# A change to a kernel

A Trainium2 kernel in Tile for eight cores. Each change is traced through the code before it is run; then its result is given, and at the end why.

## The inputs

From the reference program:

~~~python
kernel_name = 'mk_seq_postln_d1_jaxref_r8_ed8a14'
~~~

The reference program's inputs, by name, type and shape, before any split over the cores:

~~~text
L0_attn_hidden_states: bfloat16 [2, 1024, 512]
L0_attn_Wq: bfloat16 [4096, 512]
L0_attn_Wk: bfloat16 [1024, 512]
L0_attn_Wv: bfloat16 [1024, 512]
L0_attn_Wo: bfloat16 [512, 4096]
L0_ffn_W_base: bfloat16 [512, 512]
L0_ffn_b_base: bfloat16 [512]
L0_ffn_W_router: bfloat16 [8, 512]
L0_ffn_b_router: bfloat16 [8]
L0_ffn_lora_A: bfloat16 [8, 512, 16]
L0_ffn_lora_B: bfloat16 [8, 16, 512]
~~~

## The kernel

This version passes the check below.

~~~python
import numpy as np
import ml_dtypes
import concourse.tile as tile
from concourse import mybir
from concourse.bass import MemoryType
from concourse.libnrt import ArmIdentity
from concourse.replica_groups import get_dma_mask_from_physical
BF = mybir.dt.bfloat16
F32 = mybir.dt.float32
FH = mybir.dt.float16
ACTF = mybir.ActivationFunctionType
ALU = mybir.AluOpType
AX = mybir.AxisListType
P = 128
S = 1024
E = 512
D = 128
NH = 8
NKV = 2
EPS = 1e-5
MASKED = -3e38
L_TINY, L_LOW, L_HIGH = 1e-36, 1e-30, 1e34
GROUPS = [list(range(8))]
def input_shard_spec():
    g = ("core_b", "hbm")
    return {
        "L0_attn_hidden_states": ("core_a", None, None),
        "L0_attn_Wq": (g, None),
        "L0_attn_Wk": (g, None),
        "L0_attn_Wv": (g, None),
        "L0_attn_Wo": (None, g),
    }
def _segments(t):
    q0 = 4 * t
    qs = range(q0, q0 + 4)
    up = [(q + 1, q) for q in qs if q + 1 <= 7]
    lo = [(q - 1, q) for q in qs if q - 1 >= 0]
    rest = {}
    for kb in range(8):
        rest[kb] = [q for q in qs if abs(q - kb) >= 2]
    full, small = (up, lo) if len(up) == 4 else (lo, up)
    by = {n: [k for k in range(8) if len(rest[k]) == n] for n in (1, 2, 3, 4)}
    one = list(by[1])
    k = one.pop()
    banks = [[(kk, q, 1) for kk, q in small] + [(k, rest[k][0], 1)],
             [(kk, rest[kk][0], 2) for kk in by[2]],
             [(kk, q, 1) for kk, q in full]]
    k3 = by[3][0]
    k1 = one.pop()
    banks.append([(k3, rest[k3][0], 3), (k1, rest[k1][0], 1)])
    for kk in by[4]:
        banks.append([(kk, rest[kk][0], 4)])
    where, out = {}, []
    for i, bank in enumerate(banks):
        c = 512 * i
        pieces = []
        for kk, q, n in bank:
            pieces.append((kk, q, n, c))
            for m in range(n):
                where[(kk, q + m)] = c + 128 * m
            c += 128 * n
        assert c == 512 * (i + 1)
        out.append(pieces)
    fullcols, smallcols = (1024, 512), (0, 384)
    masks = {"up": fullcols if full is up else smallcols, "lo": smallcols if full is up else fullcols}
    return out, where, masks
def _consts():
    f = 1.0 / 10000.0 ** (np.arange(0, D, 2, dtype=np.float32) / D)
    ang = np.arange(S, dtype=np.float32)[None, :] * f[:, None]
    cos = np.concatenate([np.cos(ang), np.cos(ang)], 0)
    sin = np.concatenate([np.sin(ang), -np.sin(ang)], 0)
    ident = np.eye(P, dtype=np.float32)
    sel = np.zeros((P, 4, P), np.float32)
    for r in range(8):
        for a in range(16):
            for j in range(4):
                sel[16 * r + a, j, 64 * (r // 4) + 4 * a + j] = 1.0
    small = np.concatenate([ident, 0.25 * ident, sel.reshape(P, 512)], 1)
    return small.astype(ml_dtypes.bfloat16), np.concatenate([cos, sin], 1).astype(np.float16)
def kernel(tc, ins, outs):
    nc = tc.nc
    out = outs[0]
    X, Wq, Wk, Wv, Wo = (ins["L0_attn_" + n] for n in ("hidden_states", "Wq", "Wk", "Wv", "Wo"))
    Wb, bb, Wr, br, LA, LB = (ins["L0_ffn_" + n] for n in ("W_base", "b_base", "W_router", "b_router", "lora_A", "lora_B"))
    small_np, trig_np = _consts()
    smallD = nc.inline_tensor(small_np, name="small_consts")
    trigD = nc.inline_tensor(trig_np, name="trig_consts")
    from contextlib import ExitStack
    with ExitStack() as st:
        cp = st.enter_context(tc.tile_pool(name="const", bufs=1))
        wp = st.enter_context(tc.tile_pool(name="work", bufs=2))
        pp = st.enter_context(tc.tile_pool(name="probs", bufs=2))
        rp = st.enter_context(tc.tile_pool(name="rope", bufs=3))
        dp = st.enter_context(tc.tile_pool(name="dram", bufs=2, space=MemoryType.DRAM))
        ps_s = st.enter_context(tc.psum_pool(name="ps_s", bufs=2))
        ps_o = st.enter_context(tc.psum_pool(name="ps_o", bufs=2))
        ps_m = st.enter_context(tc.psum_pool(name="ps_m", bufs=2))
        small = cp.tile([P, 768], BF, name="small")
        trig = cp.tile([P, 2, S], FH, name="trig")
        xn = cp.tile([P, 8, E], BF, name="xn")
        wk = cp.tile([P, E], BF, name="wk")
        wv = cp.tile([P, 2, E], BF, name="wv")
        wq = cp.tile([P, E], BF, name="wq")
        wr = cp.tile([8, E], BF, name="wr")
        xr = cp.tile([P, 8, E], BF, name="xr")
        rl = cp.tile([P, 4, 136], BF, name="rl")
        lb = cp.tile([P, E], BF, name="lb")
        bbt = cp.tile([P, E], BF, name="bbt")
        brt = cp.tile([P, 8], BF, name="brt")
        xv = X.rearrange("o (b p) e -> p (o b) e", p=P)
        dma = nc.sync.dma_start
        trv = trigD[:, :].rearrange("p (a s) -> p a s", a=2)
        zq = cp.tile([P, 8, 16, 32], BF, name="zq")
        zo = cp.tile([P, 8, 16, 32], BF, name="zo")
        wbn, zb = xn[:, 0:4, :], xn[:, 4:8, :].rearrange("p n (i c) -> p n i c", c=32)
        wbD = dp.tile([E, E], BF, name="wbD")
        dma(out=small[:, 0:128], in_=smallD[:, 0:128])
        dma(out=xn[:, 0:1, :], in_=xv[:, 0:1, :])
        dma(out=xn[:, 1:2, :], in_=xv[:, 1:2, :])
        dma(out=xn[:, 2:4, :], in_=xv[:, 2:4, :])
        dma(out=wk[:], in_=Wk[0:128, :])
        dma(out=wq[:], in_=Wq[0:128, :])
        dma(out=xn[:, 4:6, :], in_=xv[:, 4:6, :])
        dma(out=xn[:, 6:8, :], in_=xv[:, 6:8, :])
        dma(out=trig[:, :, 0:512], in_=trv[:, :, 0:512])
        dma(out=wv[:], in_=Wv.rearrange("(b p) e -> p b e", p=P))
        dma(out=trig[:, :, 512:1024], in_=trv[:, :, 512:1024])
        def strips(dst, src, n):
            with nc.allow_non_contiguous_dma(reason="64-byte runs, off the critical path"):
                for j in range(4):
                    v = src.rearrange("(i r) (n j c) -> j r n i c", r=32, j=4, c=32)[j]
                    if n is None:
                        dma(out=dst[32 * j:32 * j + 32].rearrange("r (n i) c -> r n i c", n=4), in_=v)
                    else:
                        dma(out=dst[32 * j:32 * j + 32], in_=v[:, n])
        strips(zq[:, 1], Wq[128:256, :], None)
        strips(zq[:, 2], Wq[256:384, :], None)
        strips(zq[:, 0], Wk[128:256, :], None)
        dma(out=small[:, 128:768], in_=smallD[:, 128:768])
        for h in range(3, 8):
            strips(zq[:, h], Wq[128 * h:128 * h + 128, :], None)
        dma(out=wr[:], in_=Wr[:, :])
        dma(out=lb[:], in_=LB.rearrange("e r o -> (e r) o"))
        dma(out=bbt[:], in_=bb.rearrange("(o e) -> o e", o=1).to_broadcast([P, E]))
        dma(out=brt[:], in_=br.rearrange("(o e) -> o e", o=1).to_broadcast([P, 8]))
        with nc.allow_non_contiguous_dma(reason="lora A rows are 32 bytes"):
            for c in range(4):
                dma(out=rl[:, c, 8:136].rearrange("p (e r) -> p e r", e=8),
                    in_=LA[:, 128 * c:128 * (c + 1), :].rearrange("e p r -> p e r"))
        for t in range(2):
            dma(out=xr[:, 4 * t:4 * t + 4, :].rearrange("m j e -> m (j e)"), in_=X[0, 512 * t:512 * t + 512, :].rearrange("(m j) e -> m (j e)", j=4))
        for n in range(4):
            strips(zo[:, n], Wo, n)
        ident, qident = small[:, 0:128], small[:, 128:256]
        esel = [small[:, 256 + 128 * j:384 + 128 * j] for j in range(4)]
        cos, sin = trig[:, 0, :], trig[:, 1, :]
        ones = cp.tile([P, P], BF, name="ones")
        nc.vector.memset(ones[:], 1.0)
        ones32 = cp.tile([P, P], F32, name="ones32")
        nc.vector.memset(ones32[:], 1.0)
        invk = cp.tile([P, 8], F32, name="invk")
        for k in range(8):
            nc.gpsimd.memset(invk[:, k:k + 1], 1.0 / (k + 1))
        eps = cp.tile([P, 1], F32, name="eps")
        nc.vector.memset(eps[:], EPS)
        avg = cp.tile([P, P], BF, name="avg")
        nc.gpsimd.memset(avg[:], 1.0 / E)
        nc.scalar.preload_act_table_set("natural_log_exp_and_others")
        zero8 = cp.tile([P, 8], F32, name="zero8")
        nc.gpsimd.memset(zero8[:], 0.0)
        xT = cp.tile([P, 4, S], BF, name="xT")
        wkT = cp.tile([P, 2, 4, 128], BF, name="wkT")
        wvT = cp.tile([P, 4, 256], BF, name="wvT")
        wqT = cp.tile([P, 8, 4, 128], BF, name="wqT")
        woT = cp.tile([P, 8, E], BF, name="woT")
        wbT = cp.tile([P, 4, E], BF, name="wbT")
        kT = cp.tile([P, 2, S], FH, name="kT")
        vx = cp.tile([P, 8, 2, 130], BF, name="vx")
        nc.gpsimd.memset(vx[:, :, :, 128:129], 1.0)
        def act_copy(dst, src):
            nc.scalar.copy(dst, src)
        def dve_copy(dst, src):
            nc.vector.tensor_copy(dst, src)
        def x_transpose(b, n, copy, pool, tag):
            pt = pool.tile([P, 4, n * 128], BF, tag=tag, name="ptx0")
            for i in range(n):
                for c in range(4):
                    nc.tensor.transpose(pt[:, c, 128 * i:128 * i + 128], xn[:, b + i, 128 * c:128 * c + 128], ident)
            copy(xT[:, :, 128 * b:128 * (b + n)], pt[:])
        def keep_warm(pool, tag, n):
            scratch = pool.tile([P, 128], F32, tag=tag, name="scratch")
            for _ in range(n):
                nc.tensor.matmul(scratch[:], lhsT=ones[:], rhs=ones[:], start=True, stop=True)
        def w_transpose(dst, src, copy, pool=None, tag="m"):
            pt = (pool or ps_m).tile([P, 4, 128], BF, tag=tag, name="ptw")
            for c in range(4):
                nc.tensor.transpose(pt[:, c, :], src[:, 128 * c:128 * c + 128], ident)
            copy(dst, pt[:])
        def wv_transpose():
            pt = ps_m.tile([P, 4, 256], BF, tag="m", name="ptv")
            for b in range(2):
                for c in range(4):
                    nc.tensor.transpose(pt[:, c, 128 * b:128 * b + 128], wv[:, b, 128 * c:128 * c + 128], ident)
            act_copy(wvT[:], pt[:])
        def block_transpose(dst, z):
            nc.vector.transpose(dst, z)
        def rope(dst, src_ps, t0, n, eng=None, late=False):
            raw = rp.tile([P, n], FH, tag="raw", name="raw")
            nc.scalar.copy(raw[:], src_ps)
            def rotate():
                m2 = rp.tile([P, n], FH, tag="m2", name="m2")
                nc.vector.tensor_mul(m2[0:64, :], raw[64:128, :], sin[64:128, t0:t0 + n])
                nc.vector.tensor_mul(m2[64:128, :], raw[0:64, :], sin[0:64, t0:t0 + n])
                m1 = rp.tile([P, n], FH, tag="m1", name="m1")
                (eng or nc.gpsimd).tensor_mul(m1[:], raw[:], cos[:, t0:t0 + n])
                nc.vector.tensor_add(dst, m1[:], m2[:])
            if late:
                return rotate
            rotate()
        def k_proj(kv, t, eng=None, late=False):
            kp = ps_m.tile([P, 512], F32, tag="m", name="kp")
            for c in range(4):
                nc.tensor.matmul(kp[:], lhsT=wkT[:, kv, c, :], rhs=xT[:, c, 512 * t:512 * t + 512], start=c == 0, stop=c == 3)
            return rope(kT[:, kv, 512 * t:512 * t + 512], kp[:], 512 * t, 512, eng, late)
        def v_proj(b, copy):
            vp = ps_o.tile([P, 2, 256], F32, tag="o", name="vp")
            for i in range(2):
                for c in range(4):
                    nc.tensor.matmul(vp[:, i, :], lhsT=xT[:, c, 128 * (b + i):128 * (b + i) + 128], rhs=wvT[:, c, :], start=c == 0, stop=c == 3)
            copy(vx[:, b:b + 2, :, 0:128], vp[:].rearrange("p b (k d) -> p b k d", k=2))
        units = [(t, h) for t in range(2) for h in range(NH)]
        NU = len(units)
        qTs, prs, ons, attnT = {}, {}, {}, {}
        for t in range(2):
            attnT[t] = wp.tile([P, NH, 512], BF, tag="attnT", name="attnT")
        def q_proj(u):
            t, h = units[u]
            qp = ps_m.tile([P, 512], F32, tag="m", name="qp")
            for c in range(4):
                nc.tensor.matmul(qp[:], lhsT=wqT[:, h, c, :], rhs=xT[:, c, 512 * t:512 * t + 512], start=c == 0, stop=c == 3)
            qTs[u] = rp.tile([P, 512], FH, tag="qT", name="qT")
            rope(qTs[u][:], qp[:], 512 * t, 512)
        lall = cp.tile([P, 2, NH, 4], F32, name="lall")
        SCALE = float(1.0 / np.sqrt(D))
        plans = [_segments(t) for t in range(2)]
        nbias = cp.tile([P, 1], F32, name="nbias")
        sq = cp.tile([P, 2], F32, name="sq")
        def stand_in_sums():
            for i, src in enumerate((qTs[0][:, 0:256], kT[:, 0, 0:256])):
                nc.vector.tensor_reduce(sq[:, i:i + 1], src, axis=AX.X, op=ALU.add, apply_absolute_value=True)
        def stand_in():
            sps = ps_m.tile([P, 2], F32, tag="m", name="sps")
            nc.tensor.matmul(sps[:], lhsT=ones32[:], rhs=sq[:], start=True, stop=True)
            sqs = cp.tile([P, 2], F32, name="sqs")
            nc.vector.tensor_copy(sqs[:], sps[:])
            nc.vector.tensor_scalar(nbias[:], sqs[:, 0:1], sqs[:, 1:2], -6.2 * np.pi / 2 / (256.0 * P) ** 2, op0=ALU.mult, op1=ALU.mult)
        sps_tiles = {}
        def s_mm(u, g):
            t, h = units[u]
            banks, where, masks = plans[t]
            if g == 0:
                prs[u] = pp.tile([P, 3584], BF, tag="pr", name="pr")
            bs = banks[2 * g:2 * g + 2]
            sp = ps_s.tile([P, 1024], F32, tag="s", name="sp")
            for pieces in bs:
                for kb, q, n, c in pieces:
                    o = c - 1024 * g
                    nc.tensor.matmul(sp[:, o:o + 128 * n], lhsT=kT[:, h // 4, 128 * kb:128 * kb + 128],
                                     rhs=qTs[u][:, 128 * (q - 4 * t):128 * (q - 4 * t + n)], start=True, stop=True)
            sps_tiles[u, g] = (sp, 512 * len(bs))
        def s_exp(u, g):
            t, h = units[u]
            masks = plans[t][2]
            pr = prs[u]
            sp, w = sps_tiles.pop((u, g))
            nc.scalar.activation(pr[:, 1024 * g:1024 * g + w], sp[:, 0:w], ACTF.Exp, bias=nbias[:], scale=SCALE)
            for kind, sgn in (("up", 1), ("lo", -1)):
                c0, w0 = masks[kind]
                if c0 // 1024 == g:
                    v = pr[:, c0:c0 + w0].rearrange("p (n q) -> p n q", q=128)
                    nc.gpsimd.affine_select(out=v, in_=v, pattern=[[0, w0 // 128], [-sgn, 128]], compare_op=ALU.is_ge, fill=0.0, base=0, channel_multiplier=sgn)
        def s_group(u, g):
            s_mm(u, g)
            s_exp(u, g)
        ops = {}
        def av(u, j):
            t, h = units[u]
            where = plans[t][1]
            if j % 2 == 0:
                ops[u] = ps_o.tile([P, 2, 130], F32, tag="o", name="op")
            if j == 0:
                ons[u] = rp.tile([P, 4, 128], BF, tag="on", name="on")
            op_ = ops[u]
            q = 4 * t + j
            kbs = sorted((kb for kb in range(8) if kb != q), key=lambda kb: (abs(kb - q) == 1, where[(kb, q)]))
            for i, kb in enumerate(kbs):
                c = where[(kb, q)]
                nc.tensor.matmul(op_[:, j % 2, 0:129], lhsT=prs[u][:, c:c + 128], rhs=vx[:, kb, h // 4, 0:129], start=i == 0, stop=i == 6)
            if j % 2:
                l = lall[:, t, h, j - 1:j + 1]
                nc.vector.tensor_scalar(l, op_[:, :, 128], L_TINY, None, op0=ALU.max)
                r = rp.tile([P, 2], F32, tag="r", name="r")
                nc.vector.reciprocal(r[:], l)
                on, src, rb = ons[u][:, j - 1:j + 1, :], op_[:, :, 0:128], r[:].unsqueeze(2)
                if u < NU - 2:
                    on = ons[u][:].rearrange("p j d -> p (j d)").rearrange("p (d j r) -> p j d r", d=4, j=4)[:, j - 1:j + 1]
                    src, rb = src.rearrange("p j (r d) -> p j d r", d=4), rb.unsqueeze(3)
                nc.vector.tensor_tensor(on, src, rb.to_broadcast(list(src.shape)), op=ALU.mult)
        def t_attn(u, j0=0, n=4):
            t, h = units[u]
            if u < NU - 2:
                z = rp.tile([P, 512], BF, tag="z", name="z")
                block_transpose(z[:], ons[u][:].rearrange("p j d -> p (j d)"))
                zd = dp.tile([32, 16, 4, 32], BF, tag="zd", name="zd")
                with nc.allow_non_contiguous_dma(reason="64-byte runs, off the critical path"):
                    for g in range(4):
                        nc.sync.dma_start(out=zd[:, :, g, :], in_=z[32 * g:32 * g + 32, :].rearrange("r (n q) -> r n q", n=16))
                return lambda: nc.sync.dma_start(out=attnT[t][:, h, :], in_=zd[:].rearrange("r (d j) g q -> (r d) (j g q)", d=4))
            pt = ps_m.tile([P, n, 128], BF, tag="m", name="pta")
            for i in range(n):
                nc.tensor.transpose(pt[:, i, :], ons[u][:, j0 + i, :], ident)
            nc.vector.tensor_copy(attnT[t][:, h, 128 * j0:128 * (j0 + n)], pt[:].rearrange("p n q -> p (n q)"))
        recv, ys = {}, {}
        def wo_mm(t, j, yp, hs, first, resid=True):
            if first:
                nc.tensor.matmul(yp, lhsT=qident, rhs=xr[:, 4 * t + j, :], start=True, stop=False)
            for h in hs:
                nc.tensor.matmul(yp, lhsT=attnT[t][:, h, j:512:4], rhs=woT[:, h, :], start=h == 0 and not resid, stop=h == NH - 1)
        def add_residual(t, j, yp):
            nc.vector.scalar_tensor_tensor(ys[t][:, j, :], in0=xr[:, 4 * t + j, :], scalar=0.25, in1=yp, op0=ALU.mult, op1=ALU.add)
        def wo_block(t, j):
            if j == 0:
                ys[t] = wp.tile([P, 4, E], BF, tag="ys", name="ys")
            yp = ps_m.tile([P, E], F32, tag="m", name="yp")
            wo_mm(t, j, yp[:], range(NH), False, False)
            add_residual(t, j, yp[:])
        def exchange(t, pieces=1):
            rc = wp.tile([P, 4, E], BF, tag="recv", name="rc")
            n = 4 // pieces
            parts = [slice(n * i, n * i + n) for i in range(pieces)]
            with tc.collective(replica_groups=GROUPS, shared_outs=[rc[:, p] for p in parts], sems=pieces) as cc:
                incs = [cc.remote_dma_broadcast_einops(rc[:, p], ys[t][:, p], remote_sem=sem, rearrange="R (S a) j e -> S (R a) j e")
                        for sem, p in zip(cc.sems, parts)]
                for sem, inc, p in zip(cc.sems, incs, parts):
                    cc.wait_inc(sem, inc, acquire=[rc[:, p]])
            recv[t] = rc
        def center_base(b):
            wc = wp.tile([P, E], BF, tag="wc", name="wc")
            ws = wp.tile([P, 8], F32, tag="ws", name="ws")
            nc.vector.bn_stats(ws[:, 0:6], wbn[:, b, :])
            nc.vector.bn_aggr(ws[:, 6:8], ws[:, 0:6])
            nc.vector.tensor_scalar(wc[:], wbn[:, b, :], ws[:, 6:7], None, op0=ALU.subtract)
            stores.append(lambda: nc.sync.dma_start(out=wbD[128 * b:128 * b + 128, :], in_=wc[:]))
        def center(w, lo, hi):
            mp = ps_m.tile([P, hi - lo], F32, tag="m", name="mp")
            for c in range(4):
                nc.tensor.matmul(mp[:], lhsT=avg[:], rhs=w[:, c, lo:hi], start=c == 0, stop=c == 3)
            nc.vector.tensor_tensor(w[:, :, lo:hi], w[:, :, lo:hi], mp[:].unsqueeze(1).to_broadcast([P, 4, hi - lo]), op=ALU.subtract)
        def gather_to_root(t, oh):
            ov = out[:, 512 * t:512 * t + 512, :].rearrange("b (s p) e -> b p s e", p=64)
            near = wp.tile([P, 3, 2, 256], BF, tag="near", name="near", bufs=1)
            far = wp.tile([P, 4, 2, 256], BF, tag="far", name="far", bufs=1)
            arms = [ArmIdentity(k, n=128) for k in range(128)]
            with tc.collective(replica_groups=GROUPS, shared_outs=[near[:], far[:]], sems=2, stream=1) as cc:
                for arm in tc.SwitchCoreId([mybir.EngineType.Pool, mybir.EngineType.SP, mybir.EngineType.Activation], n=128):
                    rank = arm.logical % 8
                    chip = {a.logical % 8: a.pa for a in arms if a.logical // 8 == arm.logical // 8}
                    mask = {r: get_dma_mask_from_physical(chip[r].phys, chip[0].phys) for r in range(1, 8)}
                    if rank:
                        for i in range(2):
                            dst, sem = (near[:, rank - 1, i, :], cc.sems[0]) if rank < 4 else (far[:, rank - 4, i, :], cc.sems[1])
                            cc.remote_dma(dst, oh[i][:], remote_sem=sem, pid=chip[0].pnc, routing_id=chip[0].rid, dma_engine_mask=mask[rank])
                        continue
                    queues = (nc.sync, nc.scalar)
                    for i in range(2):
                        queues[i].dma_start(out=ov[:, :, 0, 256 * i:256 * i + 256], in_=oh[i][:])
                    cc.wait_entry_barrier(synchronizes=[near[:], far[:]])
                    for buf, sem, r0, n in ((near, cc.sems[0], 1, 3), (far, cc.sems[1], 4, 4)):
                        cc.wait_inc(sem, 2 * sum(mask[r0 + i].bit_count() for i in range(n)), acquire=[buf[:]])
                        for b in range(2):
                            queues[b].dma_start(out=ov[b, :, r0:r0 + n, :],
                                                in_=buf[64 * b:64 * b + 64, :, :, :].rearrange("p g i e -> p g (i e)"))
        def ffn(t, last=False):
            rc = recv[t]
            halves = ((0, 256), (256, 512)) if last else ((0, 512),)
            hps = [(ps_s if last else ps_m).tile([P, hi - lo], F32, tag="s" if last else "m", name="hp") for lo, hi in halves]
            pt = ps_m.tile([P, 4, 128], F32, tag="m", name="ptx")
            for js in ((0,), (1,), (2,), (3,)) if last else (range(4),):
                for hp, (lo, hi) in zip(hps, halves):
                    for j in js:
                        nc.tensor.matmul(hp[:], lhsT=esel[j], rhs=rc[:, j, lo:hi], start=j == 0, stop=j == 3)
                for c in range(4):
                    for j in js:
                        cols = [v.rearrange("p (b k) -> p b k", b=2)[:, :, j:64:4] for v in (pt[:, c, :], esel[j])]
                        nc.tensor.matmul(cols[0], lhsT=rc[:, j, 128 * c:128 * c + 128], rhs=cols[1], start=True, stop=True)
            stats = wp.tile([P, 2, 6], F32, tag="st", name="stats")
            for i, hp in enumerate(hps):
                nc.vector.bn_stats(stats[:, i, :], hp[:])
            mv = wp.tile([P, 2], F32, tag="mv", name="mv")
            nc.vector.bn_aggr(mv[:], stats[:, 0:len(halves), :])
            hT = wp.tile([P, 4, 128], BF, tag="hT", name="hT")
            nc.scalar.copy(hT[:], pt[:])
            lv = wp.tile([P, 3], F32, tag="lv", name="lv")
            nc.scalar.activation(lv[:, 0:1], mv[:, 1:2], ACTF.Ln, bias=eps[:])
            nc.scalar.activation(lv[:, 1:2], lv[:, 0:1], ACTF.Exp, scale=-0.5)
            if not last:
                hb = wp.tile([P, E], BF, tag="hb", name="hb", bufs=1)
                nc.scalar.copy(hb[:], hps[0][:])
            yield
            bps = []
            def base(stage):
                for i, (lo, hi) in enumerate(halves):
                    if stage == 0:
                        bps.append(ps_o.tile([P, hi - lo], F32, tag="o", name="bp"))
                    bp = bps[i]
                    if stage == 0:
                        for j in range(4 if last else 1):
                            nc.tensor.matmul(bp[:], lhsT=esel[j] if last else ident, rhs=(rc[:, j] if last else hb)[:, lo:hi], start=j == 0, stop=False)
                    if stage == 1 + i or (stage == 1 and not last):
                        for c in range(4):
                            nc.tensor.matmul(bp[:], lhsT=hT[:, c, :], rhs=wbT[:, c, lo:hi], start=False, stop=False)
                    if stage == 3:
                        nc.tensor.matmul(bp[:], lhsT=dstd[:], rhs=bbt[:, lo:hi], start=False, stop=False)
            if last:
                base(0)
            lp = ps_m.tile([P, 8], F32, tag="m", name="lp")
            for c in range(4):
                nc.tensor.matmul(lp[:], lhsT=hT[:, c, :], rhs=rl[:, c, 0:8], start=c == 0, stop=c == 3)
            ap = ps_m.tile([P, 128], F32, tag="m", name="ap")
            for c in range(4):
                nc.tensor.matmul(ap[:], lhsT=rl[:, c, 8:136], rhs=hT[:, c, :], start=c == 0, stop=c == 3)
            if last:
                base(1)
                base(2)
            ah = wp.tile([P, 128], F32, tag="ah", name="ah")
            nc.scalar.copy(ah[:], ap[:])
            nc.scalar.activation(lv[:, 2:3], lv[:, 0:1], ACTF.Exp, scale=0.5)
            dstd = wp.tile([P, P], BF, tag="dstd", name="dstd")
            nc.scalar.activation(dstd[:], ident, ACTF.Copy, scale=lv[:, 2:3])
            lg = wp.tile([P, 8], F32, tag="lg", name="lg")
            nc.vector.scalar_tensor_tensor(lg[:], in0=lp[:], scalar=lv[:, 1:2], in1=brt[:], op0=ALU.mult, op1=ALU.add)
            srt = wp.tile([P, 8], F32, tag="srt", name="srt")
            nc.vector.max(srt[:], lg[:])
            cum = wp.tile([P, 8], F32, tag="cum", name="cum")
            nc.vector.tensor_tensor_scan(cum[:], srt[:], zero8[:], -1.0, op0=ALU.add, op1=ALU.add)
            cnd = wp.tile([P, 8], F32, tag="cnd", name="cnd")
            tau = wp.tile([P, 1], F32, tag="tau", name="tau")
            nc.vector.tensor_tensor_reduce(cnd[:], cum[:], invk[:], 1.0, MASKED, op0=ALU.mult, op1=ALU.max, accum_out=tau[:])
            wt = wp.tile([P, 8, 16], BF, tag="wt", name="wt")
            nc.vector.tensor_scalar(wt[:], lg[:].unsqueeze(2).to_broadcast([P, 8, 16]), tau[:], 0.0, op0=ALU.subtract, op1=ALU.max)
            ev = wp.tile([P, 1], F32, tag="ev", name="ev")
            nc.vector.tensor_scalar(ev[:], mv[:, 1:2], EPS, EPS, op0=ALU.add, op1=ALU.mult)
            yield
            pt2 = ps_m.tile([P, 128], BF, tag="m", name="pt2")
            nc.tensor.transpose(pt2[:], wt[:].rearrange("p e r -> p (e r)"), ident)
            if last:
                base(3)
            hwT = wp.tile([P, 128], BF, tag="hwT", name="hwT")
            nc.vector.tensor_tensor(hwT[:], ah[:], pt2[:], op=ALU.mult)
            yield
            if not last:
                base(0)
                base(1)
                base(3)
            st2 = wp.tile([P, 2, 6], F32, tag="st2", name="st2")
            for i, (lo, hi) in enumerate(halves):
                nc.tensor.matmul(bps[i][:], lhsT=hwT[:], rhs=lb[:, lo:hi], start=False, stop=True)
            for i in range(len(halves)):
                nc.vector.bn_stats(st2[:, i, :], bps[i][:])
            mv2 = wp.tile([P, 2], F32, tag="mv", name="mv2")
            nc.vector.bn_aggr(mv2[:], st2[:, 0:len(halves), :])
            rs = wp.tile([P, 1], F32, tag="rs", name="rs")
            nc.scalar.activation(rs[:], mv2[:, 1:2], ACTF.Ln, bias=ev[:])
            nc.scalar.activation(rs[:], rs[:], ACTF.Exp, scale=-0.5)
            if last:
                nb = wp.tile([P, 1], F32, tag="nb", name="nb")
                oh = [wp.tile([P, 256], BF, tag=f"oh{i}", name="oh") for i in range(2)]
                nc.vector.scalar_tensor_tensor(nb[:], in0=mv2[:, 0:1], scalar=-1.0, in1=rs[:], op0=ALU.mult, op1=ALU.mult)
                nc.vector.tensor_scalar(oh[0][:], bps[0][:], mv2[:, 0:1], rs[:], op0=ALU.subtract, op1=ALU.mult)
                nc.scalar.activation(oh[1][:], bps[1][:], ACTF.Identity, bias=nb[:], scale=rs[:])
                gather_to_root(t, oh)
                return
            o = wp.tile([P, E], BF, tag="ot", name="ot")
            nc.vector.tensor_scalar(o[:], bps[0][:], mv2[:, 0:1], rs[:], op0=ALU.subtract, op1=ALU.mult)
            ev_ = wp.tile([P, 8, E], BF, tag="every", name="every")
            with tc.collective(replica_groups=GROUPS, shared_outs=[ev_[:]], sems=1) as cc:
                (sem,) = cc.sems
                inc = cc.remote_dma_broadcast_einops(ev_[:], o[:], remote_sem=sem, repeat="R p e -> S p R e")
                cc.wait_inc(sem, inc, acquire=[ev_[:]])
            yield
            ov = out[:, 512 * t:512 * t + 512, :].rearrange("b (s p) e -> b p s e", p=64)
            for b in range(2):
                nc.sync.dma_start(out=ov[b], in_=ev_[64 * b:64 * b + 64, :, :])
        flag = cp.tile([P, 1], mybir.dt.int32, name="flag")
        def check_sums():
            lv = lall[:].rearrange("p t h j -> p (t h j)")
            ok = cp.tile([P, 2, 64], F32, name="ok")
            cnt = cp.tile([P, 1], F32, name="cnt")
            cntb = cp.tile([P, 1], BF, name="cntb")
            nc.vector.tensor_scalar(ok[:, 0, :], lv, L_LOW, None, op0=ALU.is_ge)
            nc.vector.scalar_tensor_tensor(ok[:, 1, :], in0=lv, scalar=L_HIGH, in1=ok[:, 0, :], op0=ALU.is_le, op1=ALU.mult, accum_out=cnt[:])
            nc.vector.tensor_copy(cntb[:], cnt[:])
            call = cp.tile([P, 8, 1], BF, name="call")
            with tc.collective(replica_groups=GROUPS, shared_outs=[call[:]], sems=1) as cc:
                (sem,) = cc.sems
                inc = cc.remote_dma_broadcast_einops(call[:], cntb[:], remote_sem=sem, repeat="R p f -> S p R f")
                cc.wait_inc(sem, inc, acquire=[call[:]])
            return call
        def set_flag(call):
            fp = ps_m.tile([P, 8], F32, tag="m", name="fp")
            nc.tensor.matmul(fp[:], lhsT=ones[:], rhs=call[:].rearrange("p r f -> p (r f)"), start=True, stop=True)
            low = cp.tile([P, 1], F32, name="low")
            nc.vector.tensor_reduce(low[:], fp[:], axis=AX.X, op=ALU.min)
            nc.vector.tensor_scalar(flag[:], low[:], 64.0 * P - 0.5, None, op0=ALU.is_lt)
        def true_max_attention(t, h):
            qp = ps_m.tile([P, 512], F32, tag="m", name="qpf")
            for c in range(4):
                nc.tensor.matmul(qp[:], lhsT=wqT[:, h, c, :], rhs=xT[:, c, 512 * t:512 * t + 512], start=c == 0, stop=c == 3)
            qT = rp.tile([P, 512], FH, tag="qT", name="qTf")
            rope(qT[:], qp[:], 512 * t, 512)
            kv = h // 4
            for j in range(4):
                q = 4 * t + j
                sp = ps_s.tile([P, S], F32, tag="s", name="spf")
                for i in range(2):
                    nc.tensor.matmul(sp[:, 512 * i:512 * i + 512], lhsT=qT[:, 128 * j:128 * j + 128], rhs=kT[:, kv, 512 * i:512 * i + 512], start=True, stop=True)
                sc = wp.tile([P, S], F32, tag="scf", name="scf")
                nc.vector.tensor_copy(sc[:], sp[:])
                nc.gpsimd.memset(sc[:, 128 * q:128 * q + 128], MASKED)
                for kb, sgn in ((q - 1, -1), (q + 1, 1)):
                    if 0 <= kb < 8:
                        v = sc[:, 128 * kb:128 * kb + 128]
                        nc.gpsimd.affine_select(out=v, in_=v, pattern=[[sgn, 128]], compare_op=ALU.is_ge, fill=MASKED, base=0, channel_multiplier=-sgn)
                nm = wp.tile([P, 2], F32, tag="nmf", name="nmf")
                nc.vector.reduce_max(nm[:, 0:1], sc[:], axis=AX.X)
                nc.vector.tensor_scalar(nm[:, 1:2], nm[:, 0:1], -SCALE, None, op0=ALU.mult)
                pr = wp.tile([P, S], BF, tag="prf", name="prf")
                ls = wp.tile([P, 2], F32, tag="lsf", name="lsf")
                nc.scalar.activation(pr[:], sc[:], ACTF.Exp, bias=nm[:, 1:2], scale=SCALE, accum_out=ls[:, 0:1])
                nc.vector.reciprocal(ls[:, 1:2], ls[:, 0:1])
                nc.vector.tensor_scalar(pr[:], pr[:], ls[:, 1:2], None, op0=ALU.mult)
                pt = ps_m.tile([P, 8, 128], BF, tag="m", name="ptf")
                for kb in range(8):
                    nc.tensor.transpose(pt[:, kb, :], pr[:, 128 * kb:128 * kb + 128], ident)
                prT = wp.tile([P, 8, 128], BF, tag="prTf", name="prTf")
                nc.vector.tensor_copy(prT[:], pt[:])
                op_ = ps_o.tile([P, 128], F32, tag="o", name="opf")
                for kb in range(8):
                    nc.tensor.matmul(op_[:], lhsT=vx[:, kb, kv, 0:128], rhs=prT[:, kb, :], start=kb == 0, stop=kb == 7)
                nc.vector.tensor_copy(attnT[t][:, h, 128 * j:128 * j + 128], op_[:])
        def fallback():
            for t in range(2):
                for h in range(NH):
                    true_max_attention(t, h)
                for j in range(4):
                    wo_block(t, j)
                exchange(t)
                for _ in ffn(t):
                    pass
        def q_blocks(h):
            block_transpose(wqT[:, h, :, :].rearrange("p c d -> p (c d)"), zq[:, h, :, :].rearrange("p i c -> p (i c)"))
        def weight_blocks(u):
            if u < 5:
                q_blocks(u + 3)
            if 3 <= u <= 6:
                strips(zo[:, u + 1], Wo, u + 1)
            for h in (6, 7) if u == 9 else (u - 3,) if 3 <= u <= 8 else ():
                block_transpose(woT[:, h, :], zo[:, h, :, :].rearrange("p i c -> p (i c)"))
        def base_blocks(*cs):
            for c in cs:
                block_transpose(wbT[:, c, :], zb[:, c, :, :].rearrange("p i c -> p (i c)"))
        def fillers(u):
            out_ = []
            if u == 1:
                out_.append(lambda: k_proj(1, 0))
            if u == 2:
                out_.append(lambda: k_proj(1, 1))
            if u == 7:
                def f2():
                    pr_ = ps_m.tile([P, 4, 8], BF, tag="m", name="pr_")
                    for c in range(4):
                        nc.tensor.transpose(pr_[:, c, :], wr[:, 128 * c:128 * c + 128], ident[0:8, 0:8])
                    nc.vector.tensor_copy(rl[:, :, 0:8], pr_[:])
                out_.append(f2)
            if u == 8:
                out_.append(lambda: center(rl, 0, 136))
            if u == 10 or u == 11:
                out_ += [lambda j=j: wo_block(0, j) for j in (2 * u - 20, 2 * u - 19)]
            if 4 <= u <= 7:
                out_.append(lambda: center_base(u - 4))
            if u == 10 or u == 11:
                out_ += [lambda n=n: strips(zb[:, n], wbD[:], n) for n in (2 * u - 20, 2 * u - 19)]
            if u == 12:
                out_ += [lambda: base_blocks(0, 1), lambda: base_blocks(2, 3)]
            return out_
        with tc.manual_schedule(engines={mybir.EngineType.PE, mybir.EngineType.DVE, mybir.EngineType.SP}):
            keep_warm(ps_o, "o", 22)
            x_transpose(0, 1, act_copy, ps_m, "m")
            x_transpose(1, 1, dve_copy, ps_m, "m")
            x_transpose(2, 2, dve_copy, ps_s, "s")
            w_transpose(wkT[:, 0, :, :], wk[:], act_copy)
            w_transpose(wqT[:, 0, :, :], wq[:], dve_copy)
            rotate = k_proj(0, 0, nc.vector, late=True)
            x_transpose(4, 2, dve_copy, ps_s, "s")
            x_transpose(6, 2, act_copy, ps_s, "s")
            rotate()
            q_proj(0)
            wv_transpose()
            stand_in_sums()
            rotate = k_proj(0, 1, late=True)
            v_proj(0, act_copy)
            s_mm(0, 0)
            q_blocks(1)
            stand_in()
            s_exp(0, 0)
            rotate()
            v_proj(2, act_copy)
            q_proj(1)
            s_group(0, 1)
            q_blocks(2)
            s_group(0, 2)
            v_proj(4, act_copy)
            s_group(0, 3)
            block_transpose(wkT[:, 1, :, :].rearrange("p c d -> p (c d)"), zq[:, 0, :, :].rearrange("p i c -> p (i c)"))
            weight_blocks(0)
            v_proj(6, act_copy)
            q_proj(2)
            nc.sync.dma_start(out=wbn, in_=Wb.rearrange("(b p) e -> p b e", p=P))
            gen, reads, stores = None, [], []
            for u in range(1, NU):
                fl = fillers(u)
                if u >= 2:
                    reads.append(t_attn(u - 2))
                if len(reads) > 1:
                    reads.pop(0)()
                while stores:
                    stores.pop(0)()
                s_group(u, 0)
                if u == 12:
                    exchange(0)
                    gen = ffn(0)
                if u >= 1:
                    av(u - 1, 0)
                s_group(u, 1)
                if u >= 1:
                    av(u - 1, 1)
                if u + 2 < NU:
                    q_proj(u + 2)
                weight_blocks(u)
                if u == 15:
                    next(gen)
                s_group(u, 2)
                for f in fl[:1]:
                    f()
                if u >= 1:
                    av(u - 1, 2)
                s_group(u, 3)
                if u >= 9:
                    reads.pop(0)()
                if u >= 13:
                    next(gen)
                for f in fl[1:]:
                    f()
                if u >= 1:
                    av(u - 1, 3)
            for _ in gen:
                pass
            ys[1] = wp.tile([P, 4, E], BF, tag="ys", name="ys")
            L = NU - 1
            yt = [ps_s.tile([P, E], F32, tag="s", name="ya") for j in range(2)]
            for j in range(2):
                wo_mm(1, j, yt[j][:], range(NH - 3), j % 2, j % 2)
            t_attn(L - 1)
            av(L, 0)
            av(L, 1)
            for j in range(2):
                wo_mm(1, j, yt[j][:], [NH - 3, NH - 2], False)
            yt.append(ps_m.tile([P, E], F32, tag="m", name="yb"))
            wo_mm(1, 2, yt[2][:], range(NH - 1), False, False)
            av(L, 2)
            av(L, 3)
            t_attn(L, 0, 2)
            yt.append(ps_o.tile([P, E], F32, tag="o", name="yc"))
            wo_mm(1, 3, yt[3][:], range(3), True)
            t_attn(L, 2, 2)
            wo_mm(1, 3, yt[3][:], range(3, 5), False)
            for j in range(4):
                wo_mm(1, j, yt[j][:], range(5, NH) if j == 3 else [NH - 1], False)
                if j % 2:
                    act_copy(ys[1][:, j, :], yt[j][:])
                else:
                    add_residual(1, j, yt[j][:])
            exchange(1, 4)
            call = check_sums()
            keep_warm(ps_o, "o", 14)
            gen = ffn(1, last=True)
            next(gen, None)
            next(gen, None)
            next(gen, None)
            for _ in gen:
                pass
            set_flag(call)
        bad = nc.values_load(flag[0:1, 0:1], min_val=0, max_val=1)
        with tc.If(bad != 0):
            fallback()
~~~

## The check

Each version is built for the chip and then run in the instruction-level simulator with its race detector on. The run must end, and the outputs must be finite and agree with the reference within bounds. A version can fail by a data race, a semaphore race, a deadlock, NaN or inf, wrong values, a read of memory that it has not written, or a refusal by the build. The simulator fills memory that was never written with NaN and refuses most reads of bytes that still belong to an earlier tile. Tile gives a tile its slot at its first write; tiles of one tag take their slots in the order in which the code first writes them, while other ready work may be reordered; a deadlock over slots is found when the kernel is built.

## Change 1, to the kernel above

~~~diff
--- before.py
+++ after.py
@@ -586,10 +586,10 @@
                 out_.append(lambda: center(rl, 0, 136))
             if u == 10 or u == 11:
                 out_ += [lambda j=j: wo_block(0, j) for j in (2 * u - 20, 2 * u - 19)]
-            if 4 <= u <= 7:
-                out_.append(lambda: center_base(u - 4))
-            if u == 10 or u == 11:
-                out_ += [lambda n=n: strips(zb[:, n], wbD[:], n) for n in (2 * u - 20, 2 * u - 19)]
+            if u == 10:
+                out_ += [lambda b=b: center_base(b) for b in range(4)]
+            if u == 11:
+                out_ += [lambda n=n: strips(zb[:, n], wbD[:], n) for n in range(4)]
             if u == 12:
                 out_ += [lambda: base_blocks(0, 1), lambda: base_blocks(2, 3)]
             return out_
~~~

### Trace

1. The diff has one hunk, in `fillers`.
   - The line `if 4 <= u <= 7: out_.append(lambda: center_base(u - 4))` is removed. `center_base` calls for b = 0..3 now all sit in `u == 10`. They touch tags "wc" and "ws" of pool `wp` (bufs=2), `wbn` = `xn[:, 0:4, :]`, and the list `stores`.
   - The `strips(zb[:, n], wbD[:], n)` calls, formerly two in u = 10 and two in u = 11, are now all four in `u == 11`. They touch `wbD` (DRAM) and `zb` = `xn[:, 4:8, :]`.

2. Closures first. Does each lambda carry the right index? `lambda b=b` and `lambda n=n` bind at creation. Inside `center_base`, the lambda appended to `stores` captures that call's own `wc` and `b`. The indices are right: rows 0, 128, 256 and 384 of `wbD`.

3. Is `wbD` written before it is read? `stores` is drained by `while stores: stores.pop(0)()` near the top of each u. Stores appended in u = 10 are coded at the top of u = 11, and the four strips reading `wbD` come in `for f in fl[1:]` of u = 11, after them. `base_blocks` in u = 12 follows the strips. Code order is sound, and the tile dependencies follow it. The `wbn` load is coded before the loop, and `zb` held `xn` blocks 4 to 7, last read by the early x transposes. No unwritten read arises here.

4. Slots of "ws": four tiles over two slots. All accessors (`bn_stats`, `bn_aggr`, `tensor_scalar`) are DVE instructions of the same call, so tile 2 follows tile 0's last reader on the same queue. This closes.

5. Slots of "wc": `wp` has bufs=2 and `wc` gives no override. Its writer is `nc.vector.tensor_scalar(wc[:], ...)`; its last reader is the deferred `nc.sync.dma_start(out=wbD[...], in_=wc[:])`. In the earlier code, one `wc` was written per u in 4..7 and its store came at the top of u + 1, so at most one store was pending when the next `wc` was written. Now in u = 10, `fl` is `[wo_block(0,0), wo_block(0,1), center_base 0, 1, 2, 3]`. `fl[:1]` runs `wo_block(0,0)`; `fl[1:]` runs the other five back to back. b = 0 takes slot 0, b = 1 takes slot 1, b = 2 needs slot 0 again. That slot is free only when store 0 has read it, and store 0 is coded in u = 11.

6. Can store 0 be issued while the DVE holds at b = 2? The loop runs inside `tc.manual_schedule(engines={PE, DVE, SP})`, so the orders on DVE and SP are the written ones.
   - `reads` at that point: in u = 9 a `t_attn(7)` entry is appended, one entry is popped at the top and one later, leaving none. In u = 10 `t_attn(8)` is appended, then popped after `s_group(10, 3)`. It is empty on entering u = 11.
   - u = 11 begins with `reads.append(t_attn(9))`. As 9 < NU - 2 = 14, this issues `block_transpose(z[:], ons[9]...)` on DVE, then four `nc.sync.dma_start(out=zd[:, :, g, :], in_=z...)` on SP. Only then does `while stores` put store 0 on SP.

7. The wait chain follows. `tensor_scalar` of b = 2 (DVE) needs store 0 finished. Store 0 (SP) stands behind the four `zd` DMAs of unit 9. Those need `z`, written by the DVE transpose in u = 11. That transpose stands on DVE behind the `tensor_scalar` of b = 2, and also behind the DVE work of `av(9, 3)` that completes `ons[9]`. The Trainium skill states that the VectorE queue is strict FIFO, so nothing later on it passes the held instruction. The chain closes on itself.

8. Could the slot come free another way? The wc pool has no third buffer, and store 0 is the only instruction that finishes with tile 0. `stores` is emptied only at the top of a u, never between the four calls. Nothing breaks the cycle.

9. Remaining places: shapes and operands are unchanged, SBUF does not grow, and b = 3 would meet the same lack of a slot. The cycle of steps 5 to 7 is certain on every schedule that keeps the written DVE and SP orders, and it is the only fault found. The forecast is a deadlock over the two "wc" slots, likely found at the build.

Verdict before the run: it deadlocks (chance of passing: 4 in 100).

### Result

The version deadlocked.

~~~text
concourse.bass_interp.DeadlockException: Deadlock detected!
Tile wc_1420 (needed by I-1424, InstTensorScalarPtr from kernel.py::352) is waiting for a slot of tag 'wc' (without tag= or offset=, a tile's tag is its name) of pool 'work' (bufs=2); all of that tag's slots are held by wc_1410, wc_1415.
Tile op_1519 (needed by I-1520, InstMatmult from kernel.py::298) is waiting for a slot of tag 'o' of pool 'ps_o' (bufs=2); all of that tag's slots are held by op_1388, op_1462.
If the tiles on a line above must be live at the same time, raise bufs= for their tag or give some of them another tag.
Core 0, ins I-1427, InstBNStats from kernel.py::350 deadlocked waiting for instruction I-1424, InstTensorScalarPtr from kernel.py::352 to start in instruction I-1427
Core 0, ins I-1428, InstBNStatsAggregate from kernel.py::351 deadlocked waiting for instruction I-1427, InstBNStats from kernel.py::350 to complete in instruction I-1428
Core 0, ins I-1429, InstTensorScalarPtr from kernel.py::352 deadlocked waiting for instruction I-1428, InstBNStatsAggregate from kernel.py::351 to complete in instruction I-1429
Core 0, ins I-1429, InstTensorScalarPtr from kernel.py::352 deadlocked waiting for instruction I-1424, InstTensorScalarPtr from kernel.py::352 to start in instruction I-1429
Core 0, ins I-1437, InstTensorScalarPtr from kernel.py::301 deadlocked waiting for instruction I-1429, InstTensorScalarPtr from kernel.py::352 to start in instruction I-1437
Core 0, ins I-1439, InstReciprocal from kernel.py::303 deadlocked waiting for instruction I-1437, InstTensorScalarPtr from kernel.py::301 to complete in instruction I-1439
Core 0, ins I-1440, InstTensorTensor from kernel.py::308 deadlocked waiting for instruction I-1439, InstReciprocal from kernel.py::303 to complete in instruction I-1440
Core 0, ins I-1440, InstTensorTensor from kernel.py::308 deadlocked waiting for instruction I-1437, InstTensorScalarPtr from kernel.py::301 to start in instruction I-1440
[cut]
~~~

## Trying a fix

Steps 5 to 7 found this: I-1424 is the third `wc` write, and wc_1410 and wc_1415 hold both slots. The 'o' wait of op_1519 is likely downstream of held I-1437. Draining `stores` to one before each new `wc` frees a slot and needs no extra SBUF.

~~~diff
--- before.py
+++ after.py
@@ -346,4 +346,6 @@
             recv[t] = rc
         def center_base(b):
+            while len(stores) > 1:
+                stores.pop(0)()
             wc = wp.tile([P, E], BF, tag="wc", name="wc")
             ws = wp.tile([P, 8], F32, tag="ws", name="ws")
~~~

Store 0 is now coded before the third `wc` write and store 1 before the fourth. Each waits for earlier DVE writes, and SP has nothing before it that needs later DVE work. Stores 2 and 3 still drain at the top of u = 11, before the strips. No space is added. The remaining risk is a fault hidden behind the first in the four grouped strips, which seems small. Chance of passing: 93 in 100.

The patched version passed the check.

The run confirms that draining within u = 10 removes the deadlock, and the check found no second fault in the four grouped strips of u = 11; it was not run on a chip. The patch cures the fault and keeps the change's grouping. It gives up deferring stores 0 and 1: the third and fourth `wc` writes on DVE wait in u = 10 for them. `bufs=4` on `wc` is another place, not run.

## Why change 1 failed

The deciding rule, stated by the message, is that a third tile of a two-slot tag waits for a release. That wait alone is no deadlock; by the code it closes because the releasing store stands on SP behind DMAs that need DVE work ordered after the waiting write. The build stops while the instructions are being ordered, so no program exists and nothing reaches a chip. Before the change, each trip from u = 4 to 7 wrote one `wc`, and the next trip issued its store before the next write, so the third tile always found a slot whose store was already coded.

The trace in hindsight. Steps 5 to 7 decided it, and the message confirms the slot half by name. The SP half, with the `zd` DMAs ahead of store 0, is read from the code.

Step 3's "Code order is sound, and the tile dependencies follow it" holds for what it asks, that `wbD` is written before it is read. Step 7 gives the wrong reason where it cites the chip's strict FIFO: the deadlock is found at the build, and what keeps later DVE work behind the held write there is the written order that `manual_schedule` fixes, as step 6 says. The recounts hold: `reads` is empty entering u = 11, and one `wc` per trip was pending before.

Step 9's "b = 3 would meet the same lack of a slot" was not run by itself; in the patched version b = 3 has its own drain, of store 1. The slot line over tag 'o' was not foreseen by the trace. It is gone in the patched version, whose edit leaves that tag alone, which fits a consequence of the held DVE work.

To carry over. When calls that fill a rotating tile are bunched into one trip while the DMAs that drain it are deferred to the next, count the tiles written before the first drain against `bufs`. Under a manual schedule, also check what stands ahead of that drain on its queue.
